# A change to a kernel

A Trainium2 kernel in raw Bass. Each change is traced through the code before it is run; then its result is given, and at the end why.

## The inputs

From the reference program:

~~~python
kernel_name = 'mk_vit_tower_d1_tok_img768_r4_92568a'
~~~

The reference program's inputs, by name, type and shape:

~~~text
x: float32 [16, 3, 64, 64]
L0_tok_W0: float32 [64, 48]
L0_tok_b0: float32 [64]
L0_tok_W1: float32 [64, 192]
L0_tok_b1: float32 [64]
L0_tok_W2: float32 [64, 768]
L0_tok_b2: float32 [64]
L0_tok_Wf: float32 [192, 192]
L0_tok_bf: float32 [192]
L0_tok_idx0: int32 [4096]
L0_tok_idx1: int32 [1024]
L0_tok_idx2: int32 [256]
L0_attn_w_inp: float32 [1, 192, 576]
L0_attn_b_inp: float32 [576]
L0_attn_w_out: float32 [1, 192, 192]
L0_attn_b_out: float32 [192]
L0_attn_omega: float32 [16, 16]
L0_ffn_v_w: float32 [192]
L0_ffn_v_b: float32 []
L0_ffn_gate_w: float32 [192, 8]
L0_ffn_gate_b: float32 [8]
L0_ffn_w1: float32 [8, 192, 768]
L0_ffn_b1: float32 [8, 768]
L0_ffn_w2: float32 [8, 768, 192]
L0_ffn_b2: float32 [8, 192]
L0_ffn_out_w: float32 [2, 192]
L0_ffn_out_b: float32 [192]
L0_ffn_bk_scale: float32 [192]
~~~

## The kernel

This version passes the check below. Parts that the changes do not touch are left out, as marked.

~~~python
from contextlib import ExitStack
import numpy as np
import concourse.bass as bass
from concourse import mybir
F32, F32R, BF16 = mybir.dt.float32, mybir.dt.float32r, mybir.dt.bfloat16
U32, I32 = mybir.dt.uint32, mybir.dt.int32
ALU = mybir.AluOpType
ACT = mybir.ActivationFunctionType
AX = mybir.AxisListType.X
P = 128
B, T, D = 16, 256, 192
NT = B * T // P
TJ = T // P
KH = D // 2
EMB = 64
H, DH, NF = 12, 16, 16
HW = NF + 1
VW = DH + 1
GH = 4
NG = H // GH
NE, FF = 8, 768
GP = 5 * (NE + 1)
# ... lines 23 to 28 left out
UNITS = B
UF = NE * FF // UNITS
UT = UF // P
# ... lines 32 to 42 left out
def wait_apart(eng, sem, value):
    eng.wait_ge(sem, value)
    eng.nop(nofuse=True)
def tokens_block(nc, a, ident_r, ew1, h_dram, x2_dram, tbl_dram):
    with ExitStack() as ctx:
        sb = lambda n, s, d=F32: ctx.enter_context(nc.sbuf_tensor("t_" + n, s, d))
        sem = lambda n: ctx.enter_context(nc.semaphore(n))
        ident, made = ident_r[:].bitcast(F32), sb("made", [P, P])
# ... lines 51 to 71 left out
        RING = 4
        raw = hs[:].rearrange("p b j d -> p (b j d)").rearrange("p (n r f) -> p n r f", n=2, r=RING)
        raw_a, raw_b = raw[:, 0], raw[:, 1]
        bank = [ctx.enter_context(nc.psum_tensor(f"tk{i}", [P, 512], F32)) for i in range(8)]
# ... lines 76 to 95 left out
        def _(sp):
# ... lines 97 to 101 left out
            sp.dma_start(top[0:EMB], a["w0_b0"].unsqueeze(1).broadcast_to([EMB, B, EMB])).then_inc(top_in, 16)
            sp.dma_start(fine[EMB:P], a["up1"].unsqueeze(1).broadcast_to([EMB, B, T])).then_inc(up1_in, 16)
            sp.wait_ge(pads_ready, 3)
            sp.dma_start(tbl_dram.rearrange("(p n) c -> p (n c)", p=P), pads[:].rearrange("p n c -> p (n c)")).then_inc(pads_out, 16)
            sp.dma_start(x2_dram[B * T:].rearrange("(j p) c -> p j c", j=2), no_row[:].unsqueeze(1).broadcast_to([P, 2, XW])).then_inc(pads_out, 16)
# ... lines 107 to 119 left out
        def _(pool):
# ... lines 121 to 128 left out
            def gather(out, src, col, done):
                pool.indirect_dma_start(out=out, out_offset=None, in_=src,
                                        in_offset=bass.IndirectOffsetOnAxis(ap=idx[:, col:col + 1], axis=0)
# ... lines 132 to 145 left out
        def _(pe):
            pe.wait_ge(const_ready, 3)
            for n, (what, k) in enumerate(groups):
# ... lines 149 to 151 left out
                if what == "t2":
                    if k == 0:
                        pe.wait_ge(got2, 32)
                    for m in range(4):
                        b, j = (4 * k + m) // 2, m % 2
                        last = pe.transpose(ps[0:48, m * P:(m + 1) * P], g2[:, j, b], ident[:])
                elif what == "t1":
                    if k == 0:
                        pe.wait_ge(regrouped1, 1)
                    for m in range(4):
                        last = pe.transpose(ps[0:96, m * P:(m + 1) * P], r1[:, 4 * k + m].rearrange("p j q -> p (j q)"), ident[:])
                elif what == "p2":
# ... lines 164 to 166 left out
                    for j in range(16):
                        last = pe.matmul(ps[EMB:P, 0:B * 16], w2[:, j], v[:, j % 2, j // 2], start=j == 0, stop=j == 15)
                elif what == "p1":
                    wait_out(pe, ("t1", 2), ("t1", 3))
                    for j in range(2):
                        last = pe.matmul(ps[0:EMB, :], w1[:, j], t1[:, 8 * k:8 * k + 8, j], start=j == 0, stop=j == 1)
                elif what == "mix":
# ... lines 174 to 177 left out
                    for c in range(2):
                        b, cut = 2 * k + c, slice(c * D, (c + 1) * D)
                        pe.matmul(ps[0:EMB, cut], top[:, b], wf02[:], start=True, stop=True)
                        last = pe.matmul(ps[EMB:P, cut], o1[:, b * 64:(b + 1) * 64], wf1[:], start=True, stop=True)
                elif what == "t0":
# ... lines 183 to 186 left out
                    for m in range(4):
                        last = pe.transpose(ps[0:EMB, m * P:(m + 1) * P], r0[:, t, 4 * c + m], ident[:])
                else:
# ... lines 190 to 193 left out
                    for m in range(2):
                        b = 2 * c + m
                        last = pe.matmul(ps[:, m * D:(m + 1) * D], fine[:, b, t * P:(t + 1) * P], mix[:, b], start=True, stop=True)
                last.then_inc(group_done, 1)
        weights_before = {("t1", 0): (0,), ("t1", 1): (0,), ("p2", 0): range(1, NE), ("p1", 0): range(1, NE)}
        def copy_out(eng, par, copy, add_bias, weights):
            for n, (what, k) in enumerate(groups):
# ... lines 201 to 208 left out
                if what == "t0" and k % 4 == (par - number[("t0", k - k % 4)]) % 2:
                    t, half = k // 4, slice(8 * par, 8 * par + 8)
                    if t == 0:
                        eng.wait_ge(params_in, 16 * 8)
                        copy(r0[:, par, :, 48:], up2[:, par].unsqueeze(1).broadcast_to([P, B, 16])).then_inc(up2_spread, 1)
# ... lines 214 to 240 left out
        def _(dve):
# ... lines 242 to 245 left out
            def low_parts(e):
                dve.wait_ge(w1_high, 2 * e + 1)
                dve.tensor_tensor(w1l[:, e], raw_a[:, e % RING], w1h[:, e].bitcast(F32), ALU.subtract).then_inc(w1_low, 1)
                dve.wait_ge(w1_high, 2 * e + 2)
                dve.tensor_tensor(w1s[EMB:P, e], raw_b[EMB:P, e % RING], w1s[EMB:P, e].bitcast(F32), ALU.subtract
# ... lines 251 to 261 left out
def attention_block(nc, a, keep, h_dram, out, x2_dram, tbl_dram):
    ident_r, count, pot = keep["ident_r"], keep["count"], keep["pot"]
    ident = ident_r[:].bitcast(F32)
    w2s = keep["w2s"]
    out_tokens = out[0:B * T].rearrange("(b j p) d -> b p j d", j=TJ, p=P)
    x2_tokens = x2_dram[0:B * T].rearrange("(b j p) d -> b p j d", j=TJ, p=P)
    NP = H // 2
    HC = H // 2
    CF = HC * NF
    CV = HC * VW
    with ExitStack() as ctx:
        sb = lambda n, s, d=F32: ctx.enter_context(nc.sbuf_tensor("a_" + n, s, d))
        raw = sb("raw", [P, UT, D])
        ps = lambda n, s: ctx.enter_context(nc.psum_tensor("a_" + n, s, F32))
        sem = lambda n: ctx.enter_context(nc.semaphore(n))
        causal = sb("causal", [P, P], BF16)
        before = sb("before", [P, P], BF16)
        ones = sb("ones", [P, P], BF16)
        block_mask = sb("block_mask", [CF, HC, VW], BF16)
        own_head = sb("own_head", [CF, 2])
# ... lines 282 to 288 left out
        stats, mv, rstd1 = sb("stats", [P, TJ, 6]), sb("mv", [P, TJ, 2]), sb("rstd1", [P, TJ])
        var_eps = {n: sb("var_eps_" + n, [P, TJ]) for n in ("rstd1_ready", "rstd2_ready")}
# ... lines 291 to 296 left out
        feat = [sb(f"feat{j}", [P, 2 * H, NF]) for j in range(TJ)]
        split = [sb(f"split{j}", [P, 2 * H, 3, NF], F32R) for j in range(TJ)]
        values = sb("values", [P, 2, TJ * H + 1, VW])
        qb_t = sb("qb_t", [CF, NP, TJ, 2, P], F32R)
        kf_t = sb("kf_t", [CF, NP, T], F32R)
        qf_t = sb("qf_t", [CF, 2, P])
        state = sb("state", [CF, 2, CV])
        masked_both = sb("masked", [P, 2, GH, P])
        masked = [masked_both[:, i] for i in range(2)]
        early = masked_both[0:KH].rearrange("p n h t -> p (n h t)")
        wqk_t = early[:, 0:4 * (D + 1)].rearrange("p (n d) -> p n d", n=4)
        omega = early[:, 4 * (D + 1):4 * (D + 1) + HC * HW].rearrange("p (h f) -> p h f", h=HC)
# ... lines 309 to 311 left out
        stats2, mv2, rstd2 = sb("stats2", [P, TJ, 6]), sb("mv2", [P, TJ, 2]), sb("rstd2", [P, TJ])
# ... lines 313 to 315 left out
        gap, prob, total = sb("gap", [P, TJ]), sb("prob", [P, TJ]), sb("total", [P, TJ])
# ... lines 317 to 321 left out
        FA, FB = ps("fa", [P, 1024]), ps("fb", [P, 1024])
        R = [FA[:, 0:512], FA[:, 512:1024], FB[:, 0:512], FB[:, 512:1024]]
        S = [ps(f"s{i}", [P, GH, P]) for i in range(2)]
        AB = ps("ab", [P, 512])
        M = ps("misc", [P, 512])
        names = """w_in setup pool_const h_in xn_ready xnT_done xnT_out qk_done v_done v_out top_done shift_done
            feat_raw exp_done hi_ready lo_ready qT_done kT_done qf_done qT_out kT_out qf_out state_done state_out
            s_done s_out av_done att_ready attT_done attT_out proj_done h2_ready xn2_ready xn2T_done xn2T_out logit_done
            logit_out found gap_ready prob_ready picked chosen_ready counted slots_ready prefix_done place_step rows_ready
            scattered h2_stored x2_stored dve_step w_done gated tail rstd1_ready rstd2_ready norm_step att_step
            raw_in high low""".split()
# ... lines 333 to 335 left out
        SPARE = 4 * P - 2 * VW
# ... lines 337 to 347 left out
        fixed = lambda i: isinstance(i, int)
        known = lambda i: min(i, B) if fixed(i) else i
        @block.sync
        def _(sp):
# ... lines 352 to 357 left out
            def load_h(b):
                sp.dma_start(hb[:, b % 4], h_dram[:, bass.ds(b, 1)].rearrange("p b (j d) -> p (b j) d", j=TJ)
                             ).then_inc(s["h_in"], 16)
            def emit(i, one, two, tail, choice):
                if one and not (fixed(i) and i == B - 1):
                    if not fixed(i) or i >= 3:
# ... lines 364 to 367 left out
                if one:
                    if not (fixed(i) and i == 0):
                        wait_apart(sp, s["low"], i)
                    sp.dma_start(raw[:], a["ew2"][:, bass.ds(i, 1)].rearrange("k u f d -> k (u f) d")).then_inc(s["raw_in"], 16)
                if tail:
                    wait_apart(sp, s["h2_ready"], i - 1)
                    sp.dma_start(out_tokens[bass.ds(i - 2, 1)].rearrange("b p j d -> (b p) j d"),
                                 hb[:, (i + 2) % 4]).then_inc(s["h2_stored"], 16)
                    wait_apart(sp, s["xn2_ready"], i - 1)
                    rows = x2_tokens[bass.ds(i - 2, 1)].rearrange("b p j d -> (b p) j d")
# ... lines 378 to 384 left out
        def _(pool):
# ... lines 386 to 390 left out
            g.memset(block_mask[:], 1.0).then_inc(s["setup"], 1)
# ... lines 392 to 407 left out
            g.affine_select(out=block_mask[:], in_=block_mask[:], compare_op=ALU.is_ge, fill=0.0, base=0,
                            pattern=[[-NF, HC], [0, VW]], channel_multiplier=1).then_inc(s["setup"], 1)
            g.affine_select(out=own_head[:, 0:1], in_=own_head[:, 0:1], compare_op=ALU.is_gt, fill=0.0, base=CF // 2,
                            pattern=[[0, 1]], channel_multiplier=-1).then_inc(s["setup"], 1)
            g.affine_select(out=own_head[:, 1:2], in_=own_head[:, 1:2], compare_op=ALU.is_ge, fill=0.0, base=-(CF // 2),
                            pattern=[[0, 1]], channel_multiplier=1).then_inc(s["setup"], 1)
            pool.wait_ge(s["setup"], NSETUP + 5)
            g.affine_select(out=block_mask[:], in_=block_mask[:], compare_op=ALU.is_gt, fill=0.0, base=NF,
                            pattern=[[NF, HC], [0, VW]], channel_multiplier=-1).then_inc(s["setup"], 1)
            def rstd(ready, b, mv, out, sem_name, count):
                wait_apart(pool, s[sem_name], count)
                g.tensor_scalar(var_eps[ready][:], mv[:, :, 1], EPS_LN, None, ALU.add).then_inc(s[ready], 1)
                pool.wait_ge(s[ready], 2 * b + 1)
                g.tensor_tensor(out[:], var_eps[ready][:], minus_half[:], ALU.pow).then_inc(s[ready], 1)
            def low_part(i, j):
                wait_apart(pool, s["hi_ready"], 4 * i + 2 * j + 2)
                for n, c in ((0, 1), (1, 2)):
                    own = slice(n * H, (n + 1) * H)
                    g.tensor_tensor(split[j][:, own, c], feat[j][:, own], split[j][:, own, 0].bitcast(F32), ALU.subtract
                                    ).then_inc(s["lo_ready"], 1)
            rstd("rstd1_ready", 0, mv, rstd1, "norm_step", 4)
# ... lines 429 to 434 stand in the diff
                    wait_apart(pool, s["rows_ready"], 3 * (i - 2))
                    for j in range(TJ):
                        for k in range(2):
                            pool.indirect_dma_start(
                                out=tbl_dram, in_=entry[:, k, j], in_offset=None,
# ... lines 440 to 449 stand in the diff
            sched(pool, emit)
            pool.wait_ge(s["scattered"], 16 * 4 * B)
        def beside(o):
            first = AB[:, o:o + 2 * VW].rearrange("p (n v) -> p n v", v=VW)
            part, seg, col = first.ap
            return bass.AP(tensor=first.tensor, offset=first.offset, ap=[part, (SPARE - o, 2), seg, col])
        @block.tensor
        def _(pe):
            pe.wait_ge(s["w_in"], 160)
            pe.wait_ge(s["dve_step"], 2)
            for half, rows_n in ((0, KH), (1, KH + 1)):
                for n in range(4):
                    last = pe.matmul(R[half][0:rows_n, n * 6 * HW:(n + 1) * 6 * HW],
                                     wqk_t[:, n, half * KH:half * KH + rows_n],
                                     omega.rearrange("d h f -> d (h f)"), start=True, stop=True)
            last.then_inc(s["w_done"], 1)
            pe.wait_ge(s["gated"], 2)
            pe.wait_ge(s["dve_step"], 4)
            pe.wait_ge(s["setup"], NSETUP + 6)
            def turn(dst, src, n=KH):
                for c in range(2):
                    for j in range(TJ):
                        last = pe.transpose(dst[0:KH, c * T + j * P:c * T + (j + 1) * P],
                                            src[:, j, c * KH:(c + 1) * KH], ident[:])
                return last
# ... lines 475 to 488 stand in the diff
                def average_before():
                    pe.wait_ge(s["state_out"], i)
                    pe.wait_ge(s["qf_out"], i)
                    for c in range(2):
# ... lines 493 to 499 stand in the diff
                        pe.wait_ge(s["v_out"], i)
                    o = j * 2 * P + g * GH * VW
                    pe.wait_ge(s["s_out"], 6 * b + n + 1)
# ... lines 503 to 509 stand in the diff
                def qk(j):
                    for c in range(2):
                        last = pe.matmul(R[1 - j][:, 0:2 * H * HW], xn_t[0:KH + c, c, j * P:(j + 1) * P],
                                         wqkv[0:KH + c, c, 0:2 * H * HW], start=c == 0, stop=c == 1)
                    last.then_inc(s["qk_done"], 1)
                def turn_keys(j):
                    for n in range(NP):
                        last = pe.matmul(FB[0:CF, n * P:(n + 1) * P],
                                         split[j][:, H + 2 * n:H + 2 * n + 2].rearrange("p h c f -> p (h c f)"),
                                         ident_r[:], start=True, stop=True)
                    last.then_inc(s["kT_done"], 1)
                def turn_queries(j):
                    for n in range(NP):
                        last = pe.matmul(FA[0:CF, n * P:(n + 1) * P],
                                         split[j][:, 2 * n:2 * n + 2].rearrange("p h c f -> p (h c f)"),
                                         ident_r[:], start=True, stop=True)
                    last.then_inc(s["qT_done"], 1)
                if two:
                    score(0)
                    score(1)
                if tail:
# ... lines 531 to 536 stand in the diff
                        pe.wait_ge(s["counted"], i - 3)
                    pe.wait_ge(s["state_out"], known(i))
                    pe.wait_ge(s["logit_out"], i - 2)
                    all_of = M[:, 0:TJ * NE].rearrange("p (j e) -> p j e", j=TJ)
                    pe.matmul(all_of, before[:], chosen[:], start=True, stop=False)
# ... lines 542 to 549 stand in the diff
                        pe.wait_ge(s["qT_out"], TJ * i)
                        pe.wait_ge(s["qf_out"], i)
                    turn(R[0], xn).then_inc(s["xnT_done"], 1)
                if two:
                    score(2)
                if tail:
                    pe.wait_ge(s["attT_out"], i - 1)
                    for j in range(TJ):
                        for c in range(2):
                            last = pe.matmul(R[2][:, j * D:(j + 1) * D], att_t[0:KH + c, c, j * P:(j + 1) * P],
                                             w_out[0:KH + c, c], start=c == 0, stop=c == 1)
                    last.then_inc(s["proj_done"], 1)
                if one:
                    pe.wait_ge(s["xnT_out"], i + 1)
                    qk(0)
                if one:
                    if not (fixed(i) and i == 0):
                        pe.wait_ge(s["kT_out"], TJ * i)
                    for j in range(TJ):
                        for c in range(2):
                            last = pe.matmul(R[3][:, j * D:(j + 1) * D], xn_t[0:KH + c, c, j * P:(j + 1) * P],
                                             wqkv[0:KH + c, c, 2 * H * HW:], start=c == 0, stop=c == 1)
                    last.then_inc(s["v_done"], 1)
                if two:
                    average_before()
                if one:
                    qk(1)
                if two:
                    average(1)
                if tail:
                    pe.wait_ge(s["xn2_ready"], i - 1)
                    pe.wait_ge(s["v_out"], known(i + 1))
                    if not one:
                        pe.wait_ge(s["kT_out"], TJ * B)
                    turn(R[3], xn2).then_inc(s["xn2T_done"], 1)
                if two:
                    average(2)
                    score(3)
                if tail:
                    pe.wait_ge(s["xn2T_out"], i - 1)
                    pe.wait_ge(s["state_out"], known(i))
                    if choice:
                        pe.wait_ge(s["slots_ready"], i - 2)
                    for j in range(TJ):
                        for c in range(2):
                            last = pe.matmul(M[:, 2 * CV + j * GP:2 * CV + (j + 1) * GP].rearrange("p (n e) -> p n e", e=NE + 1),
                                             xn2_t[0:KH + c, c, j * P:(j + 1) * P],
                                             w_gate[0:KH + c, c].unsqueeze(1).broadcast_to([KH + c, GP // (NE + 1), NE + 1]),
                                             start=c == 0, stop=c == 1)
                    last.then_inc(s["logit_done"], 1)
                if two:
                    score(4)
                    score(5)
                    average(3)
                if one:
                    if tail:
# ... lines 606 to 610 left out
                if one:
                    pe.wait_ge(s["shift_done"], TJ * (i + 1))
                    pe.wait_ge(s["lo_ready"], 4 * i + 2)
                    turn_queries(0)
                if two:
                    average(4)
                if one:
                    pe.wait_ge(s["lo_ready"], 4 * (i + 1))
                    pe.wait_ge(s["kT_out"], TJ * i + 1)
                    turn_keys(1)
# ... lines 621 to 626 stand in the diff
                        pe.wait_ge(s["found"], 4 * (i - 1))
                        pe.wait_ge(s["logit_out"], i - 1)
                    for c in range(2):
                        last = pe.matmul(M[0:CF, c * CV:(c + 1) * CV], feat[0][:, H + c * HC:H + (c + 1) * HC].rearrange("p h f -> p (h f)"),
# ... lines 631 to 643 stand in the diff
            act.wait_ge(s["w_done"], 1)
            for half, n in ((0, KH), (1, KH + 1)):
                act.mul(wqkv[0:n, half, 0:2 * H * HW], R[half][0:n, 0:2 * H * HW], float(DH) ** -0.25
                        ).then_inc(s["gated"], 1)
            act.wait_ge(s["setup"], NSETUP + 6)
            act.wait_ge(s["dve_step"], 4)
            def emit(i, one, two, tail, choice):
                b = i - 1
                def features(j):
                    act.wait_ge(s["shift_done"], TJ * i + j + 1)
                    act.activation(feat[j][:], feat[j][:], ACT.Exp).then_inc(s["exp_done"], 1)
                    act.wait_ge(s["exp_done"], 4 * i + 2 * j + 1)
                    act.activation(feat[j][:], feat[j][:], ACT.Identity, bias=eps_col[:, 0:1]).then_inc(s["exp_done"], 1)
                    if not (fixed(i) and i == 0):
                        act.wait_ge(s["qT_done"], TJ * (i - 1) + j + 1)
                        act.wait_ge(s["kT_done"], TJ * (i - 1) + j + 1)
                    act.wait_ge(s["exp_done"], 4 * i + 2 * j + 2)
                    for n, at in ((0, slice(0, 3, 2)), (1, slice(0, 2))):
                        own = slice(n * H, (n + 1) * H)
                        act.copy(split[j][:, own, at], feat[j][:, own].unsqueeze(2).broadcast_to([P, H, 2, NF])
                                 ).then_inc(s["hi_ready"], 1)
# ... lines 665 to 677 stand in the diff
                    last.then_inc(s["qT_out"], 1)
                if tail:
                    act.wait_ge(s["attT_done"], i - 1)
                    act.copy(att_t[0:KH].rearrange("d c t -> d (c t)"), R[2][0:KH]).then_inc(s["attT_out"], 1)
                if one:
                    act.wait_ge(s["xnT_done"], i + 1)
                    act.copy(xn_t[0:KH].rearrange("d c t -> d (c t)"), R[0][0:KH]).then_inc(s["xnT_out"], 1)
                    act.wait_ge(s["raw_in"], 16 * (i + 1))
                    act.copy(w2s[:, bass.ds(i, 1), :, 0:D].rearrange("k u f d -> k (u f) d"), raw[:]).then_inc(s["high"], 1)
                    act.wait_ge(s["v_done"], i + 1)
                    act.copy(values[:, i % 2, 0:TJ * H, 0:DH], R[3][:, 0:TJ * D].rearrange("p (h d) -> p h d", d=DH)
                             ).then_inc(s["v_out"], 1)
                    features(0)
                if tail:
                    act.wait_ge(s["xn2T_done"], i - 1)
                    act.copy(xn2_t[0:KH].rearrange("d c t -> d (c t)"), R[3][0:KH]).then_inc(s["xn2T_out"], 1)
                if one:
                    features(1)
                    keys_out(0)
                    queries_out(0)
                    keys_out(1)
                if tail:
                    act.wait_ge(s["gap_ready"], i - 1)
                    act.activation(prob[:], gap[:], ACT.Exp).then_inc(s["prob_ready"], 1)
                if one:
                    queries_out(1)
                    act.wait_ge(s["qf_done"], i + 1)
                    if two:
                        act.wait_ge(s["av_done"], 6 * b + 2)
                    act.copy(qf_t[:], FA[0:CF, NP * P:(NP + 2) * P].rearrange("p (c t) -> p c t", c=2)).then_inc(s["qf_out"], 1)
            sched(act, emit)
        @block.vector
        def _(dve):
            v = nc.vector
            steps = [0]
            def then(ins):
                steps[0] += 1
                ins.then_inc(s["dve_step"], 1)
                dve.wait_ge(s["dve_step"], steps[0])
            dve.wait_ge(s["w_in"], 160)
            then(v.tensor_reduce(top[0:KH, 0:6], omega[:, :, 0:NF], AX, ALU.add))
            then(v.tensor_scalar(omega[:, :, NF], top[0:KH, 0:6], 0.5, None, ALU.mult))
            then(v.memset(count[:], 0.0))
            then(v.memset(eps_col[:], EPS_F))
            dve.wait_ge(s["setup"], NSETUP + 6)
            def norm_stats(src, stats, mv, sem_name, b):
# ... lines 724 to 726 left out
                for j in range(TJ):
                    v.bn_aggr(mv[:, j], stats[:, j]).then_inc(s[sem_name], 1)
            def norm_apply(src, mv, rstd, dst, sem_name, done, rstd_ready, b):
                dve.wait_ge(s[rstd_ready], 2 * (b + 1))
                for j in range(TJ):
                    v.tensor_scalar(dst[:, j], src[:, j], mv[:, j, 0:1], rstd[:, j:j + 1], ALU.subtract, ALU.mult
                                    ).then_inc(s[done if j else sem_name], 1)
            def bc(ap, n):
                return ap.unsqueeze(2).broadcast_to([P, ap.shape[1], n])
            def stats1(b):
                wait_apart(dve, s["h_in"], 16 * (b + 1))
                norm_stats(hb[:, b % 4], stats, mv, "norm_step", b)
            def apply1(b):
                if not (fixed(b) and b == 0):
                    dve.wait_ge(s["xnT_done"], b)
                dve.wait_ge(s["norm_step"], 5 * b + 4)
                norm_apply(hb[:, b % 4], mv, rstd1, xn, "norm_step", "xn_ready", "rstd1_ready", b)
            def feature_scores(i, j):
# ... lines 745 to 754 left out
                if not (fixed(i) and i == 0):
                    dve.wait_ge(s["lo_ready"], 4 * (i - 1) + 2 * j + 2)
                    dve.wait_ge(s["qf_done" if j else "state_done"], i)
                v.tensor_tensor(feat[j][:], sc[:, :, 0:NF], bc(shift[:], NF), ALU.subtract).then_inc(s["shift_done"], 1)
            def mask(i, n):
                dve.wait_ge(s["s_done"], 6 * (i - 1) + n + 1)
                if not (fixed(i) and i == 1) or n >= 2:
                    dve.wait_ge(s["av_done"], 6 * (i - 1) + n - 1)
                v.tensor_tensor(masked[n % 2], S[n % 2][:], causal[:].unsqueeze(1).broadcast_to([P, GH, P]), ALU.mult
                                ).then_inc(s["s_out"], 1)
            def emit(i, one, two, tail, choice):
# ... lines 766 to 775 stand in the diff
                    feature_scores(i, 0)
                if two:
                    mask(i, 2)
                if tail:
                    norm2(i - 2)
                if one:
                    feature_scores(i, 1)
                if two:
                    mask(i, 3)
                if more:
                    stats1(i + 1)
                if tail:
                    top_two(i - 2)
                if two:
                    mask(i, 4)
                if two:
                    mask(i, 5)
                if tail:
                    choose(i - 2)
                if more:
# ... lines 796 to 808 stand in the diff
                n = 2 * b
                dve.wait_ge(s["av_done"], 6 * (b + 1))
                v.tensor_scalar(by_j, ab[:, :, :, DH], EPS_F * NF, None, ALU.add).then_inc(s["att_step"], 1)
                dve.wait_ge(s["att_step"], n + 1)
                v.reciprocal(den[:], den[:]).then_inc(s["att_step"], 1)
                dve.wait_ge(s["att_step"], n + 2)
                if not fixed(b) or b >= 1:
                    dve.wait_ge(s["attT_done"], b)
                    dve.wait_ge(s["xn2T_done"], b)
                    dve.wait_ge(s["x2_stored"], 32 * b)
                v.tensor_tensor(att[:].rearrange("p j (h d) -> p j h d", d=DH), ab[:, :, :, 0:DH],
                                by_j.unsqueeze(3).broadcast_to([P, TJ, H, DH]), ALU.mult
                                ).then_inc(s["att_ready"], 1)
            def project(b):
                h2 = hb[:, b % 4] if fixed(b) else hb[:, (b + 4) % 4]
# ... lines 824 to 827 left out
                norm_stats(h2, stats2, mv2, "tail", b)
            def norm2(b):
                h2 = hb[:, b % 4] if fixed(b) else hb[:, (b + 4) % 4]
                dve.wait_ge(s["attT_done"], b + 1)
                dve.wait_ge(s["tail"], 5 * b + 4)
                norm_apply(h2, mv2, rstd2, xn2, "tail", "xn2_ready", "rstd2_ready", b)
            def top_two(b):
                lg = M[:, 2 * CV:2 * CV + TJ * GP].rearrange("p (j e) -> p j e", j=TJ)
# ... lines 836 to 841 left out
                v.tensor_tensor(gap[:], best[:, :, 1], best[:, :, 0], ALU.subtract).then_inc(s["gap_ready"], 1)
                v.tensor_scalar(pot[:, bass.ds(b, 1)].rearrange("p b j -> p (b j)"), lg[:, :, NE], -V_MAX, V_MAX,
                                ALU.max, ALU.min).then_inc(s["logit_out"], 1)
            def choose(b):
                dve.wait_ge(s["found"], 4 * b + 4)
                v.tensor_tensor(pick[:], eight[:].unsqueeze(1).unsqueeze(1).broadcast_to([P, 2, TJ, NE]),
                                where[:, :, 0:2].rearrange("p j k -> p k j").unsqueeze(3).broadcast_to([P, 2, TJ, NE]),
# ... lines 849 to 851 left out
            def place(b):
                n = 4 * b
                dve.wait_ge(s["prefix_done"], b + 1)
                v.tensor_tensor(slot_e[:], M[:, 0:TJ * NE].rearrange("p (j e) -> p j e", j=TJ),
                                region[:].unsqueeze(1).broadcast_to([P, TJ, NE]), ALU.add).then_inc(s["slots_ready"], 1)
                v.tensor_tensor(count[:], count[:], chosen[:], ALU.add).then_inc(s["counted"], 1)
                wait_apart(dve, s["prob_ready"], b + 1)
                v.tensor_scalar(total[:], prob[:], 1.0, None, ALU.add).then_inc(s["place_step"], 1)
                dve.wait_ge(s["slots_ready"], b + 1)
                v.tensor_tensor(sel[:], pick[:], slot_e[:].unsqueeze(1).broadcast_to([P, 2, TJ, NE]), ALU.mult
                                ).then_inc(s["place_step"], 1)
                if not fixed(b) or b >= 1:
# ... lines 864 to 872 left out
                v.tensor_tensor(entry[:, 1, :, 1], prob[:], entry[:, 0, :, 1], ALU.mult).then_inc(s["rows_ready"], 1)
# ... lines 874 to 876 left out
def experts_block(nc, a, keep, x2_dram, tbl_dram, out, v_dram, g_dram, spec_dram):
    ident_r, count, pot = keep["ident_r"], keep["count"], keep["pot"]
    ident = ident_r[:].bitcast(F32)
# ... lines 880 to 884 left out
    with ExitStack() as ctx:
        sb = lambda n, s, d=F32: ctx.enter_context(nc.sbuf_tensor("e_" + n, s, d))
        ps = lambda n, s: ctx.enter_context(nc.psum_tensor("e_" + n, s, F32))
        sem = lambda n: ctx.enter_context(nc.semaphore(n))
        w1h, w1l, w1s = (keep[n][:].rearrange("p (e u) f -> p e (u f)", e=NE) for n in ("w1h", "w1l", "w1s"))
        w2s = keep["w2s"][:].rearrange("p (e u) f d -> p e (u f) d", e=NE)
# ... lines 891 to 941 left out
        XT = ps("xt", [P, 2, TW])
        HID = ps("hidden", [P, 4, 2, TW])
        Y = ps("yp", [P, 2, 512])
        SPEC = ps("spec_p", [P, 512])
# ... lines 946 to 958 left out
        def _(sp):
# ... lines 960 to 965 left out
            sp.dma_start(scale, a["bk_scale"].broadcast_to([P, D])).then_inc(s["spec_w_in"], 16)
            sp.wait_ge(s["table_ready"], 2)
            for i in range(NTILE):
# ... lines 969 to 971 left out
                sp.dma_start(tag[:, i % 8], tbl_dram[bass.ds(at, TW)].rearrange("(j p) c -> p j c", j=2)).then_inc(tag_in[i % 8], 16)
        @block.gpsimd
        def _(pool):
# ... lines 975 to 984 left out
            g.tensor_tensor(row_of[:], ident[:, 0:NE], ident[:, 32:32 + NE], ALU.add).then_inc(s["row_of_ready"], 1)
# ... lines 986 to 991 left out
            def gather(i):
# ... lines 993 to 995 left out
                for j in range(2):
                    pool.indirect_dma_start(out=x[:, i % 2, j], out_offset=None, in_=x2_dram,
                                            in_offset=bass.IndirectOffsetOnAxis(ap=tag[:, i % 8, j, 0:1].bitcast(U32), axis=0)
# ... lines 999 to 1001 left out
            for i in range(NTILE):
# ... lines 1003 to 1007 left out
                for j in range(2):
                    pool.indirect_dma_start(out=out, in_=y[:, j], in_offset=None,
                                            out_offset=bass.IndirectOffsetOnAxis(ap=tag[:, i % 8, j, 0:1].bitcast(U32), axis=0),
# ... lines 1011 to 1019 left out
        def _(pe):
# ... lines 1021 to 1023 left out
            pe.transpose(Y[0:NT, 0, 0:P], pot[:].rearrange("p b j -> p (b j)"), ident[:]).then_inc(s["pot_done"], 1)
# ... lines 1025 to 1028 left out
            def turn(i, par, nth):
# ... lines 1030 to 1032 left out
                for c in range(2):
                    for j in range(2):
                        last = pe.transpose(XT[:, c, j * P:(j + 1) * P], x[:, par, j, c * P:(c + 1) * P], ident[:])
                last.then_inc(s["x_turned"], 1)
# ... lines 1037 to 1052 left out
            def second(i):
                e = pe.value_load(ex_i[0:1, bass.ds(i, 1)], min_val=0, max_val=NE - 1)
                if not (isinstance(i, int) and i == 0):
                    pe.wait_ge(s["y_ready"], 2 * i)
                w = lambda f, n: w2s[:, bass.ds(e, 1), f, 0:n].rearrange("p e d -> p (e d)")
                for f in range(FT):
# ... lines 1059 to 1061 left out
                    for j in range(2):
                        c = slice(j * P, (j + 1) * P)
                        pe.matmul(Y[:, j, 0:2 * D], hh[:, f, c], w(f, 2 * D), start=f == 0, stop=False, skip_group_check=True)
                        last = pe.matmul(Y[:, j, 0:D], hl[:, f, c], w(f, D), start=False, stop=False, skip_group_check=True)
                    if f % 2:
                        last.then_inc(s["y_half"], 1)
# ... lines 1068 to 1070 left out
            def spectrum(b):
# ... lines 1072 to 1074 left out
                for j in range(TJ):
                    last = pe.matmul(SPEC[:, j * D:(j + 1) * D], gf[0:EMB + 1, b % 2, j * P:(j + 1) * P], w_spec[0:EMB + 1], start=True, stop=True)
                last.then_inc(s["spec_done"], 1)
# ... lines 1078 to 1097 left out
        def _(act):
# ... lines 1099 to 1105 left out
            def high(i):
                act.wait_ge(s["x_turned"], i + 1)
                act.copy(xh[:], XT[:]).then_inc(s["x_high"], 1)
            high(0)
            def emit(i, front, back_):
                if front:
                    e = act.value_load(ex_i[0:1, bass.ds(i, 1)], min_val=0, max_val=NE - 1)
                    if not (isinstance(i, int) and i == 0):
                        act.wait_ge(s["hid_low"], 3 * i)
                    for f in range(FT):
                        act.wait_ge(s["hid_done"], FT * i + f + 1)
                        act.activation(hid[:, f], HID[:, f % 4, f // 4], ACT.Gelu_apprx_tanh,
                                       bias=b1[:, bass.ds(e, 1), f]).then_inc(s["hid_ready"], 1)
                    if not (isinstance(i, int) and i == NTILE - 1):
                        high(i + 1)
# ... lines 1121 to 1152 left out
        def _(dve):
# ... lines 1154 to 1166 left out
            then(g.tensor_scalar(jump[:], sums[0][:, PAD:], float(-TW), float(REGION), ALU.mult, ALU.add))
# ... lines 1168 to 1171 left out
            per_tile = lambda ap: ap.unsqueeze(1).broadcast_to([1, NTILE, NE])
            then(g.tensor_tensor(past[:], tile_no[:].unsqueeze(2).broadcast_to([1, NTILE, NE]), per_tile(start), ALU.is_ge))
            then(g.tensor_reduce(ex_f[:], past[:, :, 0:NE - 1], AX, ALU.add))
            g.tensor_copy(ex_i[:], ex_f[:]).then_inc(s["table_ready"], 1)
            then(g.tensor_tensor(past[:], past[:], per_tile(jump[:]), ALU.mult))
            then(g.tensor_reduce(row_f[:], past[:], AX, ALU.add))
            then(g.scalar_tensor_tensor(out=row_f[:], in0=tile_no[:], scalar=float(TW), in1=row_f[:], op0=ALU.mult, op1=ALU.add))
# ... lines 1179 to 1181 left out
            g.tensor_tensor(b2[32:32 + NE], raw_b2[32:32 + NE], b2[32:32 + NE].bitcast(F32), ALU.subtract).then_inc(s["b2_low"], 1)
            dve.wait_ge(s["spec_w_in"], 64)
            g.tensor_tensor(w_spec[:], w_spec[:], scale, ALU.mult).then_inc(s["spec_w"], 1)
            def low_x(i):
# ... lines 1186 to 1188 left out
                g.tensor_tensor(xl[:], XT[:, 0], xh[:, 0].bitcast(F32), ALU.subtract).then_inc(s["x_low"], 1)
                g.tensor_tensor(xl1[:], XT[:, 1], xh[:, 1].bitcast(F32), ALU.subtract).then_inc(s["x_low"], 1)
            expert = {}
            def stage(i):
# ... lines 1193 to 1195 left out
                for n, w in enumerate((w1h, w1l, w1s)):
                    g.tensor_copy(w1[:, i % 2, n], w[:, bass.ds(e, 1)].rearrange("p e f -> p (e f)").bitcast(F32)).then_inc(s["staged"], 1)
# ... lines 1198 to 1202 left out
            def chain_setup():
# ... lines 1204 to 1207 left out
                chain(g.tensor_scalar(turn_x[:, :, :, 0], turn_x[:, :, :, 1], -1.0, None, ALU.mult))
# ... lines 1209 to 1213 left out
            def chain_step(k):
                chain(g.tensor_tensor(part[:, 0], sol[:, k + 1], sol[:, k], ALU.add))
                chain(g.tensor_tensor(part[:, 1], sol[:, k + 1, :, :, ::-1],
                                      turn_x[:, k].unsqueeze(2).broadcast_to([LANES, SEG, 2, 2]), ALU.mult))
                chain(g.tensor_tensor(sol[:, k + 2], part[:, 0], part[:, 1], ALU.add))
            def chain_carries():
                for c in range(2):
                    m = sol[:, SL + 1, :, 0, c]
                    chain(g.scalar_tensor_tensor(out=part[:, 0, :, 0, c], in0=m, scalar=-1.0, in1=m, op0=ALU.mult, op1=ALU.max))
                chain(g.tensor_tensor(size, part[:, 0, :, 0, 0], part[:, 0, :, 0, 1], ALU.max))
                chain(g.reciprocal(size, size))
                per_seg = size.unsqueeze(2).broadcast_to([LANES, SEG, 2])
                for r in range(2):
                    m = sol[:, SL + 1 - r]
                    chain(g.tensor_tensor(carry[:, :, r, 0, :, 0], m[:, :, :, 0], per_seg, ALU.mult))
                    chain(g.tensor_tensor(carry[:, :, r, 1, :, 0], m[:, :, :, 1], per_seg, ALU.mult))
                    chain(g.tensor_copy(carry[:, :, r, 1, :, 1], carry[:, :, r, 0, :, 0]))
                    chain(g.tensor_scalar(carry[:, :, r, 0, :, 1], carry[:, :, r, 1, :, 0], -1.0, None, ALU.mult))
            def chain_carry(n):
                tmp = part[:, 0, 0:4].rearrange("p a b c -> p a (b c)")
                chain(g.tensor_tensor(tmp, carry[:, n].rearrange("p r c u d -> p (r c) (u d)"),
                                      vec[:, n].rearrange("p u c -> p (u c)").unsqueeze(1).broadcast_to([LANES, 4, 4]), ALU.mult))
                chain(g.tensor_reduce(vec[:, n + 1].rearrange("p u c -> p (u c)"), tmp, AX, ALU.add))
            def chain_run(c):
                if c == 0:
                    chain(g.tensor_copy(coef[:, :, :, 0], vec[:, :, :, 0]))
                    chain(g.tensor_scalar(coef[:, :, :, 1], vec[:, :, :, 1], -1.0, None, ALU.mult))
                else:
                    chain(g.tensor_copy(coef, vec[:, :, :, ::-1]))
                chain(g.tensor_tensor(terms, sol[:, 1:].rearrange("p k s u c -> p k s (u c)"),
                                      coef.rearrange("p s u c -> p s (u c)").unsqueeze(1).broadcast_to([LANES, SL + 1, SEG, 4]),
                                      ALU.mult))
                chain(g.tensor_reduce(run[:, :, :, c], terms, AX, ALU.add))
            def chain_ratio():
                now, before = run[:, 1:], run[:, 0:SL]
                by_c = lambda t: t.rearrange("p c k s -> p k s c")
                chain(g.tensor_tensor(by_c(prod), before, before, ALU.mult))
                chain(g.tensor_tensor(inverse, prod[:, 0], prod[:, 1], ALU.add))
                chain(g.reciprocal(inverse, inverse))
                chain(g.tensor_tensor(by_c(prod), now, before, ALU.mult))
                chain(g.tensor_tensor(ratio[:, 0], prod[:, 0], prod[:, 1], ALU.add))
                chain(g.tensor_tensor(by_c(prod), now, before[:, :, :, ::-1], ALU.mult))
                chain(g.tensor_tensor(ratio[:, 1], prod[:, 1], prod[:, 0], ALU.subtract))
                chain(g.tensor_tensor(ratio, ratio, inverse.unsqueeze(1).broadcast_to([LANES, 2, SL, SEG]), ALU.mult))
            def chain_green():
# ... lines 1259 to 1265 left out
                chain(g.tensor_tensor(z[:, 1], z[:, 1], turn_x[0:B, :, :, 1].rearrange("p k s -> p (k s)"), ALU.subtract))
                chain(g.tensor_tensor(sq, z, z, ALU.mult))
# ... lines 1268 to 1270 left out
                for c in range(2):
                    chain(g.tensor_tensor(in_order(c), ratio[0:B, 1 - c], inverse[0:B], ALU.mult))
# ... lines 1273 to 1295 left out
            for i in range(NTILE + 1):
# ... lines 1297 to 1302 left out
                if i < NTILE:
                    for f in range(0, FT, 2):
                        dve.wait_ge(s["hid_high"], 3 * i + f // 2 + 1)
                        g.tensor_tensor(hl[:, f:f + 2].rearrange("p f t -> p (f t)"), hid[:, f:f + 2].rearrange("p f t -> p (f t)"),
                                        hh[:, f:f + 2].rearrange("p f t -> p (f t)").bitcast(F32), ALU.subtract).then_inc(s["hid_low"], 1)
                        if f == 0 and i + 1 < NTILE:
                            low_x(i + 1)
                if i > 0:
                    for j in range(2):
                        dve.wait_ge(s["low_ready"], 2 * (i - 1) + j + 1)
                        g.scalar_tensor_tensor(out=y[:, j], in0=Y[:, j, 0:D], scalar=tag[:, (i - 1) % 8, j, 1:2], in1=y[:, j],
                                               op0=ALU.mult, op1=ALU.add).then_inc(s["y_ready"], 1)
                if i < NTILE:
                    g.tensor_copy(pick[:], row_of[:, bass.ds(expert[i], 1)].broadcast_to([P, P])).then_inc(s["picked"], 1)
# ... lines 1317 to 1319 left out
def vit_layer(nc, a, out):
# ... lines 1321 to 1324 left out
    with ExitStack() as ctx:
        sb = lambda n, s: ctx.enter_context(nc.sbuf_tensor(n, s, F32))
        ident_r = ctx.enter_context(nc.sbuf_tensor("ident", [P, P], F32R))
        count = ctx.enter_context(nc.sbuf_tensor("count", [P, TJ, NE], BF16))
        pot = sb("pot", [P, B, TJ])
        w1 = {n: ctx.enter_context(nc.sbuf_tensor("x_" + n, [P, UNITS, UF], F32R)) for n in ("w1h", "w1l", "w1s")}
        tokens_block(nc, a, ident_r, w1, h_dram, x2_dram, tbl_dram)
        w2s = ctx.enter_context(nc.sbuf_tensor("x_w2s", [P, UNITS, UT, 2 * D], F32R))
        keep = dict(ident_r=ident_r, count=count, pot=pot, w2s=w2s, **w1)
        attention_block(nc, a, keep, h_dram, out, x2_dram, tbl_dram)
        experts_block(nc, a, keep, x2_dram, tbl_dram, out, v_dram, g_dram, spec_dram)
def layouts(i):
# ... lines 1337 to 1355 left out
    def halves(w, b):
        n = w.shape[1]
        return np.concatenate([w.reshape(2, KH, n).transpose(1, 0, 2), np.broadcast_to(b, (1, 2, n))], 0)
# ... lines 1359 to 1380 left out
~~~

## The check

Each version is built for the chip and then run in the instruction-level simulator with its race detector on. The run must end, and the outputs must be finite and agree with the reference within bounds. A version can fail by a data race, a semaphore race, a deadlock, NaN or inf, wrong values, a read of memory that it has not written, or a refusal by the build. The simulator fills memory that was never written with NaN and refuses most reads of bytes that still belong to an earlier tile.

## Change 1, to the kernel above

~~~diff
--- before.py
+++ after.py
@@ -429,6 +429,11 @@
             def emit(i, one, two, tail, choice):
                 if tail:
                     rstd("rstd2_ready", i - 2, mv2, rstd2, "tail", 5 * (i - 2) + 4)
+                if one:
+                    low_part(i, 0)
+                    if not (fixed(i) and i == B - 1):
+                        rstd("rstd1_ready", i + 1, mv, rstd1, "norm_step", 5 * (i + 1) + 4)
+                    low_part(i, 1)
                 if choice:
                     if not fixed(i) or i >= 4:
                         pool.wait_ge(s["scattered"], 64 * (i - 3))
@@ -440,10 +445,6 @@
                                 out_offset=bass.IndirectOffsetOnAxis(ap=slot[:, k, j:j + 1], axis=0)
                             ).then_inc(s["scattered"], 16)
                 if one:
-                    low_part(i, 0)
-                    if not (fixed(i) and i == B - 1):
-                        rstd("rstd1_ready", i + 1, mv, rstd1, "norm_step", 5 * (i + 1) + 4)
-                    low_part(i, 1)
                     wait_apart(pool, s["high"], i + 1)
                     v = lambda c: w2s[:, bass.ds(i, 1), :, c * D:(c + 1) * D].rearrange("k u f d -> k (u f) d")
                     g.tensor_tensor(v(1), raw[:], v(0).bitcast(F32), ALU.subtract).then_inc(s["low"], 1)
@@ -475,14 +476,14 @@
             def emit(i, one, two, tail, choice):
                 b = i - 1
                 def score(n):
-                    g, j = n // 2, n % 2
-                    if n < 2:
+                    j, g = n // NG, n % NG
+                    if g == 0:
                         pe.wait_ge(s["kT_out"], TJ * b + j + 1)
                         pe.wait_ge(s["qT_out"], TJ * b + j + 1)
                     if not (fixed(i) and i == 1) or n >= 2:
                         pe.wait_ge(s["s_out"], 6 * b + n - 1)
                     for p in range(2):
-                        last = pe.matmul(S[j][:, 2 * p:2 * p + 2].rearrange("p h t -> p (h t)"),
+                        last = pe.matmul(S[n % 2][:, 2 * p:2 * p + 2].rearrange("p h t -> p (h t)"),
                                          kf_t[:, 2 * g + p, j * P:(j + 1) * P],
                                          qb_t[:, 2 * g + p, j].rearrange("p h t -> p (h t)"), start=True, stop=True)
                     last.then_inc(s["s_done"], 1)
@@ -493,7 +494,7 @@
                         pe.matmul(AB[:, 2 * P + c * CV:2 * P + (c + 1) * CV], qf_t[:, c], state[:, c],
                                   start=False, stop=False, skip_group_check=True)
                 def average(n):
-                    g, j = n // 2, n % 2
+                    j, g = n // NG, n % NG
                     if n == 0:
                         if not fixed(i) or i >= 2:
                             pe.wait_ge(s["att_ready"], i - 1)
@@ -503,7 +504,7 @@
                     for r in range(GH):
                         h = j * H + g * GH + r
                         own_and_zeros = values[:, (i + 1) % 2, h:TJ * H + 1:TJ * H - h]
-                        last = pe.matmul(beside(o + r * VW), masked[j][:, r],
+                        last = pe.matmul(beside(o + r * VW), masked[n % 2][:, r],
                                          own_and_zeros.unsqueeze(1).broadcast_to([P, 2, 2, VW]),
                                          start=n == 0 and r == 0, stop=True, skip_group_check=True)
                     last.then_inc(s["av_done"], 1)
@@ -531,6 +532,8 @@
                     pe.wait_ge(s["att_ready"], i - 1)
                     pe.wait_ge(s["kT_out"], TJ * known(i))
                     turn(R[2], att).then_inc(s["attT_done"], 1)
+                if two:
+                    average(0)
                 if choice:
                     pe.wait_ge(s["chosen_ready"], i - 2)
                     if not fixed(i) or i >= 4:
@@ -542,8 +545,6 @@
                     for j in range(TJ):
                         pe.matmul(all_of, ones[:], count[:, j].unsqueeze(1).broadcast_to([P, TJ, NE]), start=False, stop=False)
                     pe.matmul(M[:, NE:2 * NE], ones[:], chosen[:, 0], start=False, stop=True).then_inc(s["prefix_done"], 1)
-                if two:
-                    average(0)
                 if one:
                     pe.wait_ge(s["xn_ready"], i + 1)
                     if not (fixed(i) and i == 0):
@@ -621,6 +622,13 @@
                 if two:
                     average(5)
                 if one:
+                    pe.wait_ge(s["qT_out"], TJ * i + 1)
+                    for c in range(2):
+                        last = pe.transpose(FA[0:CF, NP * P + c * P:NP * P + (c + 1) * P],
+                                            feat[1][:, c * HC:(c + 1) * HC].rearrange("p h f -> p (h f)"), ident[:])
+                    last.then_inc(s["qf_done"], 1)
+                    turn_queries(1)
+                if one:
                     if not (fixed(i) and i == 0):
                         pe.wait_ge(s["state_out"], i)
                     if tail:
@@ -631,13 +639,6 @@
                                          values[:, i % 2, c * HC:(c + 1) * HC].rearrange("p h v -> p (h v)"),
                                          start=True, stop=True)
                     last.then_inc(s["state_done"], 1)
-                if one:
-                    pe.wait_ge(s["qT_out"], TJ * i + 1)
-                    for c in range(2):
-                        last = pe.transpose(FA[0:CF, NP * P + c * P:NP * P + (c + 1) * P],
-                                            feat[1][:, c * HC:(c + 1) * HC].rearrange("p h f -> p (h f)"), ident[:])
-                    last.then_inc(s["qf_done"], 1)
-                    turn_queries(1)
             sched(pe, emit)
         @block.scalar
         def _(act):
@@ -665,13 +666,13 @@
                 def keys_out(j):
                     act.wait_ge(s["kT_done"], TJ * i + j + 1)
                     if two:
-                        act.wait_ge(s["s_done"], 6 * b + 5 + j)
+                        act.wait_ge(s["s_done"], 6 * b + NG * (j + 1))
                     act.copy(kf_t[:, :, j * P:(j + 1) * P], FB[0:CF, 0:NP * P].rearrange("p (n t) -> p n t", n=NP)
                              ).then_inc(s["kT_out"], 1)
                 def queries_out(j):
                     act.wait_ge(s["qT_done"], TJ * i + j + 1)
                     if two:
-                        act.wait_ge(s["s_done"], 6 * b + 5 + j)
+                        act.wait_ge(s["s_done"], 6 * b + NG * (j + 1))
                     for r in range(2):
                         last = act.activation(qb_t[:, :, j, r], FA[0:CF, 0:NP * P].rearrange("p (n t) -> p n t", n=NP),
                                               ACT.Copy, scale=own_head[:, r:r + 1])
@@ -766,10 +767,11 @@
                 more = one and not (fixed(i) and i == B - 1)
                 if two:
                     mask(i, 0)
+                    take_state(i - 1)
+                if two:
+                    mask(i, 1)
                 if choice:
                     place(i - 3)
-                if two:
-                    mask(i, 1)
                 if tail:
                     project(i - 2)
                 if one:
@@ -796,13 +798,13 @@
                     apply1(i + 1)
                 if two:
                     normalise(i - 1)
-                if one:
-                    dve.wait_ge(s["state_done"], i + 1)
-                    if two:
-                        dve.wait_ge(s["av_done"], 6 * (i - 1) + 2)
-                    v.tensor_tensor(state[:], M[0:CF, 0:2 * CV].rearrange("p (c x) -> p c x", c=2),
-                                    block_mask[:].rearrange("p h v -> p (h v)").unsqueeze(1).broadcast_to([CF, 2, CV]),
-                                    ALU.mult).then_inc(s["state_out"], 1)
+            def take_state(b):
+                dve.wait_ge(s["state_done"], b + 1)
+                if not fixed(b) or b >= 1:
+                    dve.wait_ge(s["av_done"], 6 * (b - 1) + 2)
+                v.tensor_tensor(state[:], M[0:CF, 0:2 * CV].rearrange("p (c x) -> p c x", c=2),
+                                block_mask[:].rearrange("p h v -> p (h v)").unsqueeze(1).broadcast_to([CF, 2, CV]),
+                                ALU.mult).then_inc(s["state_out"], 1)
             def normalise(b):
                 ab = AB[:].rearrange("p (j x) -> p j x", j=TJ)[:, :, 0:H * VW].rearrange("p j (h v) -> p j h v", v=VW)
                 by_j = den[:].rearrange("p (j h) -> p j h", j=TJ)
~~~

### Trace

1. Hunks in order.
- Pool `emit`: both `low_part` calls and `rstd("rstd1_ready", i + 1, ...)` move ahead of the table scatter (`split`, `rstd1`, `scattered`, `rows_ready`).
- PE `score`: `j, g = n // NG, n % NG`, with the PSUM tile now `S[n % 2]`.
- PE `average`: the same index change, and `masked[n % 2]`.
- PE: `average(0)` moves ahead of the prefix matmuls (AB against M).
- PE: the `qf` transposes and `turn_queries(1)` move ahead of the state matmuls (FA against M).
- ACT: the `s_done` waits in `keys_out` and `queries_out` become `6 * b + NG * (j + 1)`.
- DVE: `place` now follows `mask(i, 1)`. The state copy becomes `take_state(i - 1)`, one trip later, after `mask(i, 0)`.

2. Index change. NG = 3, so n = 0,1,2 give j = 0 with g = 0,1,2, and n = 3,4,5 give j = 1. All six pairs occur once. `kf_t[:, 2 * g + p]` reaches 5 with NP = 6. The mask is the same causal square for each diagonal block, and DVE already uses `S[n % 2]` and `masked[n % 2]`. In `average`, h = j*12 + g*4 + r covers 0 to 23, and o = j*256 + g*68. Scores, masks and products therefore pair by n.

3. Does alternation of the two S banks still hold? Score n waits `s_out >= 6b + n - 1`, which is mask n-2 finished. For b = 5, n = 0 this is 29, which is mask 4 of b = 4, the last user of S[0]. For n = 3 it is 32, which is mask 1 of b = 5, the last user of S[1]. Mask n waits `av_done >= 6b + n - 1`, which is average n-2 finished, so the masked slot is free. Both closed by those counts.

4. Score inputs. The `g == 0` wait fires at n = 0 (`kT_out`, `qT_out` >= 2b+1) and at n = 3 (2b+2). The j = 0 scores need only the first half and the j = 1 scores need the second, so each read is covered.

5. Can ACT overwrite a half still being scored? `keys_out(0)` and `queries_out(0)` write half 0 and wait for 6b+3, meaning scores 0,1,2. Half 1 waits for 6b+6, all scores. These match the new readers exactly. PE issues score(5) before the printed `turn_queries(0)` and `turn_keys(1)`, so these waits close no cycle.

6. AB accumulation. `average(0)` has `start` at r = 0 and clears AB's bits. The Trainium skill's PSUM page states that a later matmul without the flag overwrites clear columns and adds on set ones. At that point columns 0 to 84 and the spare 478 to 511 have been written. `average_before` then covers 256 to 459 with clear bits, overwrites, and the j = 1 averages add. The zeros beside each head reach at most column 476 (443 + 34 columns), below SPARE = 478. Seen from j = 0, head 11 ends at 220, below 256. The sum survives the new order.

7. `average(0)` ahead of the prefix: it waits `att_ready >= i - 1` for i >= 2, so normalise(i-2) has finished reading AB. It also waits `v_out >= i`, supplied in trip i-1, and `s_out >= 6b + 1`, supplied by `mask(i, 0)`, the first DVE item. It needs neither `place` nor `take_state`.

8. `take_state` timing. It waits `state_done >= b + 1 = i`, posted at the end of PE trip i-1. Its other wait is `av_done >= 6(b-1)+2`, from trip i-1. `average_before` of b-1 precedes `average(1)` of b-1, so the old `state` has been read. At b = 0 the wait is dropped and no earlier reader exists. The last state, b = 15, is taken at i = 16, where `two` still holds. `state_out` reaches 16 there, matching `known(i)`.

9. Could anything overwrite M before the delayed read? After the state group of trip i-1, PE's next M writes in trip i are the prefix, which waits `state_out >= known(i)`, and the logits, which have the same wait. State matmuls of trip i wait `state_out >= i`. At i = 1 there is no prefix or logit, and the state group waits for 1. At i = 2 the logits wait for 2. At i = 17 the prefix waits for 16, already reached. No PE write shares the bank with the `take_state` read.

10. Does the `state_out` wait lock with the moved `place`? DVE: mask0 needs score(0); `take_state` needs only trip i-1; mask1 needs score(1), issued before the prefix. `place(i - 3)` then needs `prefix_done >= i - 2`. The prefix needs `average(0)`, hence mask0, plus `chosen_ready`, `counted` and `state_out`, all posted. At i = 3 it wants `prefix_done` 1 and `state_out` 3, both produced. PE passes to score(2), needing mask0, and `average(1)`, needing mask1. Those come ahead of `project`. The order has no cycle.

11. `place` against M: it reads columns 0 to 15 and posts `slots_ready`; the logits of a choice trip wait `slots_ready >= i - 2`. The state group follows those logits and waits `found` and `logit_out` too. That ordering is intact after the move.

12. The FA move. The `qf` transposes wait `qT_out >= 2i + 1`, so ACT has read the FA query columns. They write columns 768 to 1023, and `turn_queries(1)` writes 0 to 767. ACT's copy of `qf` comes after `queries_out(1)`, which waits `qT_done >= 2i + 2`, so it reads the shared second bank only when PE has finished. `feat[1]` and `split[1]` are ready by the earlier `lo_ready >= 4(i + 1)`. Next trip `turn(R[0], xn)` waits `qT_out >= 2i` and `qf_out >= i` in its own numbering.

13. State inputs after the move: `feat[0]` is rewritten only by `feature_scores(i+1, 0)`, which waits `state_done >= i + 1`. `values[i % 2]` is rewritten at i+2 after a later `v_done`, and the skill's tensor page says matmuls complete in program order. The later position leaves both intact.

14. Pool move. `low_part(i, 0)` waits `hi_ready >= 4i + 2`; ACT posts that after waiting for the previous `qT_done` and `kT_done`, so `split` is free without the scatter. `rstd1` keeps `norm_step >= 5(i+1)+4`, behind apply1(i) on DVE. Scatter waits for its predecessor, `scattered >= 64(i - 3)`, and for `rows_ready >= 3(i - 2)`; both stay.

15. Can the later scatter block DVE? Lines 864 to 872 are left out. A reuse wait for the preceding batch would be met by Pool's trip i-1 scatter, whose low parts need no trip i work. In trip i, rstd2 comes first and DVE needs it for norm2, before features(1); then low_part(i,0), rstd1 and low_part(i,1) keep their mutual order. `low` follows the scatter as before, so SP's raw load is not newly dependent.

16. Names: `take_state` stands at the level of `normalise`, is bound before scheduling runs, and keeps the same operands on VectorE.

17. Forecast: no fault follows from the printed lines. The riskiest access is the delayed M read in `take_state`, closed by `pe.wait_ge(s["state_out"], known(i))` before prefix and logits and `pe.wait_ge(s["state_out"], i)` before the next state. The left-out `place` lines leave a small remainder.

Verdict before the run: it passes the check (chance of passing: 90 in 100).

### Result

The version passed the check.

## Why change 1 passed

A near version failed with a data race:

~~~text
PsumBankConflict: PSUM bank conflict (core 0): Activation READ(a_fa) and the earlier PE WRITE(a_fa) both use PSUM bank 1, partitions 0-31, and nothing orders them: the earlier instruction is PE instruction #210 and engine Activation is only synchronized with PE instructions through #204.
Prior Instruction I-1188 :  PE Matmult out=[dt.float32@a_fa_set+640:[[1024, 96], [1, 128]]] in=[dt.float32r@ident_set:[[128, 128], [1, 128]], dt.float32r@a_split1_set+480:[[1152, 128], [1, 96]]] start_tensor_calc=True stop_tensor_calc=True tile_size=(128, 128) tile_position=(0, 0)  update:S[b_qT_done]++1
[cut]
~~~

From that version to this one (the hunks that bear on the fault; 2 others are left out):

~~~diff
--- before.py
+++ after.py
@@ -697,14 +698,13 @@
                     queries_out(0)
                     keys_out(1)
-                if one:
+                if tail:
+                    act.wait_ge(s["gap_ready"], i - 1)
+                    act.activation(prob[:], gap[:], ACT.Exp).then_inc(s["prob_ready"], 1)
+                if one:
+                    queries_out(1)
                     act.wait_ge(s["qf_done"], i + 1)
                     if two:
                         act.wait_ge(s["av_done"], 6 * b + 2)
                     act.copy(qf_t[:], FA[0:CF, NP * P:(NP + 2) * P].rearrange("p (c t) -> p c t", c=2)).then_inc(s["qf_out"], 1)
-                if tail:
-                    act.wait_ge(s["gap_ready"], i - 1)
-                    act.activation(prob[:], gap[:], ACT.Exp).then_inc(s["prob_ready"], 1)
-                if one:
-                    queries_out(1)
             sched(act, emit)
         @block.vector
~~~

The easiest place to break is PSUM bank 1 of FA. After the moved PE block, the `qf` transposes write columns 768 to 1023 and `turn_queries(1)` writes 0 to 767, so both touch columns 512 to 1023, which is bank 1. `qf_done` is posted before `turn_queries(1)`, so that semaphore alone does not order an ACT read of the bank against those matmuls.

The passing ACT code runs `queries_out(1)` first. Its `act.wait_ge(s["qT_done"], TJ * i + j + 1)` with j = 1 asks for 2i + 2, the increment on the last of those matmuls. The `qf_t` copy comes behind it.

The near version copied `qf_t` straight after `qf_done` and called `queries_out(1)` later. Its message fits: the write is at `a_fa_set+640`, which is n = 5 of `turn_queries(1)`, PE #210, updating `qT_done`. Activation was synchronized only through #204, six instructions earlier, and `turn_queries` issues six matmuls. The ACT instruction is cut off, so its being the `qf_t` copy is likely. The columns are disjoint. The deciding rule, from the PSUM page and the message, is per bank and partitions.

The change's other main risk, the delayed read of M in `take_state`, is held by the PE waits on `state_out` before the prefix, logit and state matmuls.

On a chip. No chip run of this version is shown, and a pass in the simulator leaves that open.

The trace in hindsight. The forecast was right. Step 12 decided it: it named the shared second bank and `queries_out(1)` waiting `qT_done >= 2i + 2`, exactly the protection missing in the near version. The trace ranked `take_state` as riskiest; steps 8 to 10 close that one, with counts that hold.

Step 13 is false in "rewritten only by `feature_scores(i+1, 0)`": ACT's `Exp` and `Identity` activations also rewrite `feat[0]` in place. They wait on `shift_done`, posted after that DVE write, so the closure stands.

Step 15 rested on left-out lines of `place`, and step 16 on where the left-out DVE `sched` call stands. The pass settles both for this check.

To carry over. When a PE block that fills several column ranges of one PSUM bank is moved, or the ACT copies behind it are reordered, check that each reader waits for the last matmul into that bank, not only for the one that wrote its own columns, or that the later matmuls into that bank wait for the reader.
